# Two-layer modulated transformer: three attentions and two routed expert feed-forward stages

A Trainium2 kernel in Tile, and a series of changes to it. Each change is traced through the code, then its result is given.

The kernel runs eight batches of 512 tokens through two layers, with `xs[b]` holding each batch in SBUF for the later stages and `spill` and `spill2` keeping copies in DRAM. In `attention2` the main loop goes over `b`, `sg`, `pr` and `i`; between the score blocks it steps generators from `side`, so projections, `output`, the next `prologue`, `gating` and `by_expert` are traced among the attention work. `gating` saves `xs[b]` to `spill2[b]`, normalises it in place and picks experts; `experts1` then multiplies sorted rows by the weights in `wall`, and `combine` gathers the results by indirect DMA and adds them into `acc`. Data dependencies are taken from the traced order, and each tile waits for a slot of its tag at its first write. In the expert loop only the PE is held to code order, by `tc.manual_schedule(engines={mybir.EngineType.PE})`.

## The inputs

The reference program's inputs, by name, type and shape:

~~~text
L0_attn_hidden_states: float32 [8, 512, 256]
L0_attn_w_qkv: float32 [256, 384]
L0_attn_k_pos: float32 [8, 16, 8]
L0_attn_v_pos: float32 [8, 16, 8]
L0_attn_k_cw1: float32 [128, 128]
L0_attn_k_cb1: float32 [128]
L0_attn_k_cw2: float32 [128, 8]
L0_attn_k_cb2: float32 [8]
L0_attn_v_cw1: float32 [128, 128]
L0_attn_v_cb1: float32 [128]
L0_attn_v_cw2: float32 [128, 8]
L0_attn_v_cb2: float32 [8]
L0_attn_mem_ck: float32 [8, 1, 8]
L0_attn_mem_cv: float32 [8, 1, 8]
L0_attn_w_gate: float32 [256, 96]
L0_attn_b_gate: float32 [96]
L0_attn_w_out: float32 [256, 256]
L0_ffn_gate_weight: float32 [32, 128, 256]
L0_ffn_up_weight: float32 [32, 128, 256]
L0_ffn_down_weight: float32 [32, 256, 128]
L0_ffn_topk_idx: int32 [2048, 4]
L0_ffn_topk_weight: float32 [2048, 4]
L0_c: float32 [8, 256]
L0_wmod: float32 [256, 1536]
L1_attn_c_attn_w: float32 [256, 768]
L1_attn_c_attn_b: float32 [768]
L1_attn_c_proj_w: float32 [256, 256]
L1_attn_c_proj_b: float32 [256]
L1_attn_cam_gate: float32 [128]
L1_attn_cam_w0: float32 [1]
L1_attn_cam_w1: float32 [1]
L1_ffn_ln_w: float32 [256]
L1_ffn_ff_ln_w: float32 [256]
L1_ffn_wq: float32 [256, 2048]
L1_ffn_wk: float32 [256, 512]
L1_ffn_wv: float32 [256, 512]
L1_ffn_wo: float32 [2048, 256]
L1_ffn_wg: float32 [256, 16]
L1_ffn_w1: float32 [16, 256, 256]
L1_ffn_w3: float32 [16, 256, 256]
L1_ffn_w2: float32 [16, 256, 256]
L1_c: float32 [8, 256]
L1_wmod: float32 [256, 1536]
~~~

## The kernel

This version passes the check below. Parts that the changes do not touch are left out, as marked.

~~~python
from contextlib import ExitStack
import numpy as np
import concourse.bass as bass
import concourse.tile as tile
from concourse import mybir
from concourse.masks import make_identity
from concourse._compat import with_exitstack
F32 = mybir.dt.float32
I32 = mybir.dt.int32
BF16 = mybir.dt.bfloat16
U32 = mybir.dt.uint32
AF = mybir.ActivationFunctionType
ALU = mybir.AluOpType
AX = mybir.AxisListType
PSUM = bass.MemoryType.PSUM
P = 128
B, S, D = 8, 512, 256
NT = S // P
NEG = -1.0e30
BIG = 3.0e38
EPS = 1e-5
H0, KV0, G0, DH0 = 32, 8, 4, 8
BLK = 16
NBLK = S // BLK
WIN = 64
# ... lines 26 to 32 left out
GROUPS = [range(0, B - 2), range(B - 2, B)]
# ... lines 34 to 73 left out
def laid_out(x):
# ... lines 75 to 85 left out
    a["pos"] = np.tile(np.concatenate(pos, axis=1), (P // BLK, 1))
    a["cw1"] = np.stack([np.tile(x[f"L0_attn_{n}_cw1"].reshape(BLK, DH0, P), (P // BLK, 1, 1)) for n in "kv"], axis=1)
    a["cb1"] = np.stack([x[f"L0_attn_{n}_cb1"] for n in "kv"], axis=1)
    a["kcw2"] = np.tile(x["L0_attn_k_cw2"], (1, 16))
    a["kcb2"] = np.tile(x["L0_attn_k_cb2"], 16)[:, None]
    a["vcw2"] = np.tile(x["L0_attn_v_cw2"], (1, G0))
    a["vcb2"] = np.tile(x["L0_attn_v_cb2"], G0)[None, :]
# ... lines 93 to 98 left out
    def chunks(m):
        return m.reshape(m.shape[0], 2, P, m.shape[2]).transpose(0, 2, 1, 3).reshape(m.shape[0], P, -1)
# ... lines 101 to 121 left out
def program(ctx: ExitStack, tc: tile.TileContext, a: dict, out: bass.AP):
    nc = tc.nc
    turn = [0]
    def evac(o, i, pattern="VA"):
        turn[0] += 1
        if pattern[turn[0] % len(pattern)] == "V":
            nc.vector.tensor_copy(o, i)
        else:
            nc.scalar.copy(o, i)
    def load(pool, name, src=None, shape=None):
        src = a[name] if src is None else src
        t = pool.tile(list(shape or src.shape), src.dtype, name=name, tag=name)
        nc.sync.dma_start(t, src)
        return t
    def load_k(pool, name, queue=None):
        src = a[name]
        t = pool.tile([P, src.shape[0] // P, src.shape[1]], F32, name=name, tag=name)
        (queue or nc.sync).dma_start(t, src.rearrange("(k p) m -> p k m", p=P))
        return t
    def load_rows(pool, name):
        n = a[name].shape[1]
        t = pool.tile([P, n], F32, name=name, tag=name)
        nc.sync.dma_start(t, a[name].to_broadcast([P, n]))
        return t
    keep = ctx.enter_context(tc.tile_pool(name="keep", bufs=1))
    dp = ctx.enter_context(tc.tile_pool(name="dram", bufs=1, space=bass.MemoryType.DRAM))
    spill = [dp.tile([P, NT, D], F32, name=f"spill{b}", tag=f"spill{b}") for b in range(B)]
    spill2 = [dp.tile([P, NT, D], F32, name=f"spill2{b}", tag=f"spill2{b}") for b in range(B)]
    xs, ex = [], {}
    ident = keep.tile([P, P], F32, name="ident", tag="ident")
    make_identity(nc, ident)
    mhalf = keep.tile([P, NT], F32, name="mhalf", tag="mhalf")
# ... lines 154 to 156 left out
    none = keep.tile([P, 1], F32, name="none", tag="none")
    nc.gpsimd.memset(none, 0.0)
    ones_b = keep.tile([P, P], BF16, name="ones_b", tag="ones_b")
    nc.gpsimd.memset(ones_b, 1.0)
    lowtri_b = keep.tile([P, P], BF16, name="lowtri_b", tag="lowtri_b")
    nc.gpsimd.memset(lowtri_b, 1.0)
    nc.gpsimd.affine_select(lowtri_b, lowtri_b, pattern=[[-1, P]], compare_op=ALU.is_ge, fill=0.0, base=0, channel_multiplier=1)
    rows1 = [[dp.tile([n * P, D], F32, name=f"rows1_{w}{g}", tag=f"rows1_{w}{g}") for w in "xy"] for g, n in enumerate(R1)]
# ... lines 165 to 169 left out
    with tc.tile_pool(name="modw", bufs=2) as mw, tc.tile_pool(name="modp", bufs=2, space=PSUM) as mp:
        for n in ("L0", "L1"):
            cT = mw.tile([P, 2, B], F32, name="cT", tag="cT")
            nc.sync.dma_start(cT, a[f"{n}_cT"].rearrange("(k p) b -> p k b", p=P))
            wm = mw.tile([P, 2, 6 * D], F32, name="wm", tag="wm")
            nc.sync.dma_start(wm, a[f"{n}_wmod"].rearrange("(k p) m -> p k m", p=P))
            sc = mw.tile([P, 2, B], F32, name="sc", tag="sc")
            nc.scalar.activation(sc, cT, AF.Silu)
            mt = keep.tile([P, 12, B], F32, name=f"modt_{n}", tag=f"modt_{n}")
            pt = mp.tile([P, 12, B], F32, name="pmt", tag="pmt")
# ... lines 180 to 185 left out
            mr = mw.tile([B, 6 * D], F32, name="modr", tag="modr")
            for j in range(3):
                pr = mp.tile([B, 512], F32, name="pmr", tag="pmr")
# ... lines 189 to 193 left out
            for j in (2, 5):
                v = mr[:, j * D:(j + 1) * D]
                sg = mw.tile([B, D], F32, name="sg", tag="sg")
                nc.vector.tensor_scalar(sg, v, 0.0, 2.0, ALU.is_ge, ALU.mult)
                ab = mw.tile([B, D], F32, name="ab", tag="ab")
# ... lines 199 to 202 left out
            md = dp.tile([B, 6 * D], F32, name=f"modr_{n}", tag=f"modr_{n}")
            nc.sync.dma_start(md, mr)
            mod_r.append(md)
    def mod_rows(layer, b, first, n, pool, name):
        t = pool.tile([P, n * D], F32, name=name, tag=name)
        nc.sync.dma_start(t, mod_r[layer][b:b + 1, first * D:(first + n) * D].to_broadcast([P, n * D]))
        return t
    def rsqrt(pool, v, name):
        r = pool.tile([P, NT], F32, name=name, tag=name)
        nc.gpsimd.tensor_scalar(r, v, EPS, None, ALU.add)
        nc.gpsimd.tensor_tensor(r, r, mhalf, ALU.pow)
        return r
    def layer_norm(pool, xb):
        st = pool.tile([P, NT, 6], F32, name="ln_st", tag="ln_st")
        mv = pool.tile([P, NT, 2], F32, name="ln_mv", tag="ln_mv")
        for i in range(NT):
            nc.vector.bn_stats(st[:, i, :], xb[:, i, :])
            nc.vector.bn_aggr(mv[:, i, :], st[:, i, :])
        r = rsqrt(pool, mv[:, :, 1], "ln_r")
        xn = pool.tile([P, NT, D], F32, name="xn", tag="xn")
        for i in range(NT):
            nc.vector.tensor_scalar(xn[:, i, :], xb[:, i, :], mv[:, i, 0:1], r[:, i:i + 1], ALU.subtract, ALU.mult)
        return xn
    def features_first(xn, hT, psum, scale, shift=None):
        for k in range(2):
            pt = psum.tile([P, 512], F32, name="pT", tag="T")
            for i in range(NT):
                nc.tensor.transpose(pt[:, i * P:(i + 1) * P], xn[:, i, k * P:(k + 1) * P], ident)
            if shift is None:
                nc.vector.tensor_scalar(hT[:, k, :], pt, scale[k], None, ALU.mult)
            else:
                nc.vector.tensor_scalar(hT[:, k, :], pt, scale[k], shift[k], ALU.mult, ALU.add)
    def modulated(layer, half, b):
        mt, j = mod_t[layer], 6 * half
        return [mt[:, j + 2 + k, b:b + 1] for k in range(2)], [mt[:, j + k, b:b + 1] for k in range(2)]
    def attention0():
        with ExitStack() as cx:
            cp = cx.enter_context(tc.tile_pool(name="a0c", bufs=1))
            pS = cx.enter_context(tc.tile_pool(name="a0S", bufs=7, space=PSUM))
            pO = cx.enter_context(tc.tile_pool(name="a0O", bufs=1, space=PSUM))
# ... lines 243 to 248 left out
            nsin0 = cp.tile([P, NT, 4], F32, name="nsin0", tag="nsin0")
            nc.vector.tensor_scalar(nsin0, sin0, -1.0, None, ALU.mult)
            m1000 = cp.tile([P, 1], F32, name="m1000", tag="m1000")
            nc.gpsimd.memset(m1000, -1000.0)
            mb = cp.tile([P, 5, P], BF16, name="mb", tag="mb")
            idb = cp.tile([P, P], BF16, name="idb", tag="idb")
            nc.vector.tensor_copy(idb, ident)
            OWN, OLD, OLD0, WM, WM0 = range(5)
            NX = 5
            XA = [cp.tile([P, 2, G0, 4, 32], F32, name=f"XA{n}", tag=f"XA{n}") for n in range(NX)]
            XB = cp.tile([P, 2, G0, 4, 32], F32, name="XB", tag="XB")
            for t in XA + [XB]:
                nc.gpsimd.memset(t, 0.0)
            XK = [cp.tile([P, 2, 2, 4, 32], F32, name=f"XK{n}", tag=f"XK{n}") for n in range(2)]
            with tc.tile_pool(name="a0t", bufs=1) as tp:
# ... lines 264 to 267 left out
            KT = [cp.tile([P, 2, 2, 64 + S], F32, name=f"KT{n}", tag=f"KT{n}") for n in range(2)]
            V0 = [cp.tile([P, NT, 8, 48], F32, name=f"V0{n}", tag=f"V0{n}") for n in range(2)]
            V1 = [cp.tile([P, NT, 8, 32], F32, name=f"V1{n}", tag=f"V1{n}") for n in range(2)]
            VC = [cp.tile([P, 2, 4, 32], F32, name=f"VC{n}", tag=f"VC{n}") for n in range(2)]
# ... lines 272 to 278 left out
            wk = cx.enter_context(tc.tile_pool(name="a0w", bufs=2))
            wk1 = cx.enter_context(tc.tile_pool(name="a0w1", bufs=1))
            pp = cx.enter_context(tc.tile_pool(name="a0p", bufs=8))
            def bank(name):
                return pS.tile([P, 512], F32, name=name, tag="S")
            def rows(hq, w=32):
                return slice(32 * hq, 32 * hq + w)
            state = {}
            def prologue(b):
                st = state[b] = {}
                xb = st["x"] = wk.tile([P, NT, D], F32, name="xb", tag="xb")
                nc.sync.dma_start(xb, a["x"][b].rearrange("(i p) d -> p i d", p=P))
                xn = layer_norm(wk1, xb)
                hT = wk1.tile([P, 2, S], F32, name="hT", tag="hT")
# ... lines 293 to 300 left out
                qs = st["qs"] = wk1.tile([P, 2, S], F32, name="qs", tag="qs")
# ... lines 302 to 308 left out
                kvp = wk1.tile([P, NT, P], F32, name="kvp", tag="kvp")
                gt = st["gt"] = wk.tile([P, NT, 2, 16, 3], F32, name="gt", tag="gt")
                for i in range(NT):
# ... lines 312 to 314 left out
                    r1 = wk.tile([P, 40, 4, 2], F32, name="r1", tag="r1")
                    r2 = wk.tile([P, 40, 4, 2], F32, name="r2", tag="r2")
# ... lines 317 to 344 left out
                for w in range(2):
                    xk = wk1.tile([P, NT, DH0, KV0, 8], F32, name="xk", tag="xk")
# ... lines 347 to 359 left out
                    hw = wk1.tile([P, KV0, NBLK], F32, name="hid", tag=f"hid{w}")
# ... lines 361 to 367 left out
                bc = st["bc"] = wk1.tile([P, 2, 16, NBLK], F32, name="bc", tag="bc")
# ... lines 369 to 371 left out
                ckr = wk1.tile([P, 2, 4, NBLK], F32, name="ckr", tag="ckr")
# ... lines 373 to 383 left out
                cv = wk1.tile([P, 2, 4, DH0], F32, name="cv", tag="cv")
# ... lines 385 to 391 left out
            def choose(b, i):
# ... lines 393 to 398 left out
                def turned(x, name, bufs, act=True):
                    o = wk.tile([P, 2, G0, P], F32, name=name, tag=name, bufs=bufs)
                    for hh in range(2):
                        pt = bank("pt")
                        for g in range(G0):
                            nc.tensor.transpose(pt[:, g * P:(g + 1) * P], x[:, hh, g].rearrange("p q s -> p (q s)"), ident)
                        nc.scalar.copy(o[:, hh].rearrange("p g t -> p (g t)"), pt)
                    return o
                qT = turned(xa, "qT", 2)
                sc = wk1.tile([P, 2, G0, 4, NBLK], F32, name="sc", tag="sc")
# ... lines 409 to 416 left out
                mx = wk.tile([P, H0], F32, name="mx", tag="mx")
                nc.vector.tensor_reduce(mx, scn, AX.X, ALU.max)
                imp = wk1.tile([P, KV0, NBLK], F32, name="imp", tag="imp")
# ... lines 420 to 427 left out
                im = wk.tile([P, KV0], F32, name="im", tag="im")
                nc.vector.tensor_reduce(im, imp, AX.X, ALU.max)
                nc.vector.tensor_scalar(im, im, 0.25, -1000.0, ALU.mult, ALU.max)
                ie = wk1.tile([P, KV0, NBLK], F32, name="ie", tag="ie")
                nc.vector.scalar_tensor_tensor(ie, imp, 0.25, im.unsqueeze(2).to_broadcast([P, KV0, NBLK]), ALU.mult, ALU.subtract)
                nc.scalar.activation(ie, ie, AF.Exp)
                thr = wk.tile([P, KV0], F32, name="thr", tag="thr")
# ... lines 435 to 439 left out
                if i:
                    m8 = wk.tile([P, KV0, 8], F32, name="m8", tag="m8")
                    top = wk1.tile([P, KV0, NBLK], F32, name="top", tag="top")
# ... lines 443 to 447 left out
                rep = wk1.tile([P, KV0, nb], F32, name="rep", tag="rep")
# ... lines 449 to 453 left out
                bm = wk1.tile([P, 2, G0, 4, nb], F32, name="bm", tag="bm")
                old = wk.tile([P, 2, G0, 4], F32, name="old", tag="old")
# ... lines 456 to 490 left out
                bw = wk1.tile([P, H0, nw], F32, name="bw", tag="bw")
                nc.gpsimd.tensor_tensor(bw, bmn[:, :, nb - nw:], band[:, 12 - nw:].unsqueeze(1).to_broadcast([P, H0, nw]), ALU.add)
                mw = wk.tile([P, H0], F32, name="mw", tag="mw")
# ... lines 494 to 501 left out
                mfn = wk.tile([P, 2, G0, 4], F32, name="mfn", tag="mfn")
# ... lines 503 to 517 left out
            def attend(b, i):
# ... lines 519 to 522 left out
                ao = wk.tile([P, 2, 16, DH0], F32, name="ao", tag="ao")
                pending = []
                def epilogue(hh, po):
                    so = wk1.tile([P, G0, P], F32, name="so", tag="so")
# ... lines 527 to 531 left out
                    rs = wk.tile([P, 16, 3], F32, name="rs", tag="rs")
                    nc.vector.reciprocal(rs, o[:, :, :, 8])
                    nc.vector.tensor_tensor(rs, rs, st["gt"][:, i, hh], ALU.mult)
                    tm = wk.tile([P, 16, 3, DH0], F32, name="tm", tag="tm")
# ... lines 536 to 538 left out
                    if hh:
# ... lines 540 to 543 left out
                        aT = wk.tile([P, 2, P], F32, name="aT", tag="aT")
# ... lines 545 to 548 left out
                        ty = wk.tile([P, D], F32, name="ty", tag="ty")
                        nc.vector.tensor_tensor(ty, py[:, :D], st["ga"], ALU.mult)
                        nc.gpsimd.tensor_tensor(st["x"][:, i, :], st["x"][:, i, :], ty, ALU.add)
                        nc.sync.dma_start(spill[b][:, i, :], st["x"][:, i, :])
                def values(hh, j, pe, po):
                    if j is None:
                        nc.tensor.matmul(po, vc[:, hh].rearrange("p q s -> p (q s)"), ecT[:, hh].rearrange("p g t -> p (g t)"), start=True, stop=False, skip_group_check=True)
# ... lines 556 to 566 left out
                def flush():
                    while pending:
                        f, *args = pending.pop(0)
                        f(*args)
                for hh in range(2):
                    po = None
                    for j in list(range(i + 1)) + [-1]:
# ... lines 574 to 597 left out
                        for hq in range(4):
                            e = pp.tile([P, 512], F32, name="e", tag="e")
# ... lines 600 to 602 left out
                        if po is None:
                            po = pO.tile([P, 512], F32, name="po", tag="O")
# ... lines 605 to 610 left out
            def interleave(*gens):
                gens = [g for g in gens if g is not None]
                while gens:
                    for g in list(gens):
                        if next(g, StopIteration) is StopIteration:
                            gens.remove(g)
# ... lines 617 to 623 left out
    def ffn0():
        with ExitStack() as cx:
            cp = cx.enter_context(tc.tile_pool(name="f0c", bufs=1))
            wk = cx.enter_context(tc.tile_pool(name="f0w", bufs=2))
            wp = cx.enter_context(tc.tile_pool(name="f0e", bufs=3))
            pg = cx.enter_context(tc.tile_pool(name="f0g", bufs=2, space=PSUM))
            po = cx.enter_context(tc.tile_pool(name="f0o", bufs=2, space=PSUM))
            pT = cx.enter_context(tc.tile_pool(name="f0T", bufs=2, space=PSUM))
            nt = B0 * NT
            ti = cp.tile([P, nt, K0], I32, name="ti", tag="ti")
            nc.sync.dma_start(ti, a["tki"].rearrange("(n p) k -> p n k", p=P))
            tw = cp.tile([P, nt, K0], F32, name="tw", tag="tw")
            nc.sync.dma_start(tw, a["tkw"].rearrange("(n p) k -> p n k", p=P))
            tf = cp.tile([P, nt, K0], F32, name="tf", tag="tf")
            nc.vector.tensor_copy(tf, ti)
            wexp = cp.tile([P, nt, E0], F32, name="wexp", tag="wexp")
            full = [P, nt, E0]
            for k in range(K0):
                dst = wexp if k == 0 else wk.tile(full, F32, name="wtmp", tag="wtmp")
# ... lines 643 to 647 left out
            for b in range(B0):
                xn = layer_norm(wk, xs[b])
                hT = cp.tile([P, 2, S], F32, name=f"f0h{b}", tag=f"f0h{b}")
                features_first(xn, hT, pT, *modulated(0, 1, b))
                hTs.append(hT)
                ys.append(cp.tile([P, NT, D], F32, name=f"f0y{b}", tag=f"f0y{b}"))
            for e in range(E0):
                we = wp.tile([P, 768], F32, name="we", tag="we")
                nc.sync.dma_start(we, a["we0"][e])
                for b in range(B0):
                    g = pg.tile([P, 512], F32, name="g", tag="g")
                    u = pg.tile([P, 512], F32, name="u", tag="u")
# ... lines 660 to 662 left out
                    sg = wk.tile([P, S], F32, name="sg", tag="sg", bufs=3)
                    nc.scalar.activation(sg, g, AF.Silu)
                    nc.vector.tensor_tensor(sg, sg, u, ALU.mult)
                    for i in range(NT):
                        if i % 2 == 0:
                            o = po.tile([P, 2, D], F32, name="o", tag="o")
# ... lines 669 to 680 left out
    def attention1():
        with ExitStack() as cx:
            cp = cx.enter_context(tc.tile_pool(name="a1c", bufs=1))
            wk = cx.enter_context(tc.tile_pool(name="a1w", bufs=2))
            hp = cx.enter_context(tc.tile_pool(name="a1h", bufs=3))
            pmm = cx.enter_context(tc.tile_pool(name="a1mm", bufs=3, space=PSUM))
            pS = cx.enter_context(tc.tile_pool(name="a1S", bufs=2, space=PSUM))
            pT = cx.enter_context(tc.tile_pool(name="a1T", bufs=3, space=PSUM))
# ... lines 689 to 691 left out
            lw = cp.tile([P, 1], F32, name="lw", tag="lw")
# ... lines 693 to 697 left out
            def probabilities(lhs, rhs, dst):
                for i in range(NT):
                    ti = slice(i * P, (i + 1) * P)
                    ps = pS.tile([P, 512], F32, name="ps", tag="S")
                    for k, (l, r) in enumerate(zip(lhs, rhs)):
                        nc.tensor.matmul(ps, l[:, ti], r, start=k == 0, stop=k == len(lhs) - 1)
                    nm = hp.tile([P, 2], F32, name="nm", tag="nm")
                    nc.vector.tensor_reduce(nm[:, 0:1], ps, AX.X, ALU.max, negate=True)
                    nc.vector.tensor_scalar(nm[:, 0:1], nm[:, 0:1], SC1, None, ALU.mult)
                    pr = hp.tile([P, S], F32, name="pr", tag="pr")
# ... lines 708 to 710 left out
                    pt = pT.tile([P, 512], F32, name="pt", tag="T")
# ... lines 712 to 714 left out
            for b in range(B):
                xb = xs[b]
                xn = layer_norm(wk, xb)
                hT = wk.tile([P, 2, S], F32, name="hT", tag="hT")
                features_first(xn, hT, pT, *modulated(1, 0, b))
                ga = mod_rows(1, b, 2, 1, wk, "ga")
                qk = wk.tile([P, 4, S], F32, name="qk", tag="qk")
                for c in range(4):
                    pq = pmm.tile([P, 512], F32, name="pq", tag="mm")
# ... lines 724 to 726 left out
                vt = wk.tile([P, NT, D], F32, name="vt", tag="vt")
                for i in range(NT):
                    pv = pmm.tile([P, 512], F32, name="pv", tag="mm")
# ... lines 730 to 732 left out
                prT = wk.tile([P, NT, S], F32, name="prT", tag="prT")
                probabilities([qk[:, 0, :]], [qk[:, 2, :]], prT)
                px = pmm.tile([P, 512], F32, name="px", tag="mm")
                for j in range(NT):
                    nc.tensor.matmul(px, vt[:, j, :P], prT[:, j, :], start=j == 0, stop=j == NT - 1)
                th = wk.tile([P, S], F32, name="th", tag="th")
                nc.scalar.activation(th, px, AF.Tanh, scale=camg)
                nc.vector.scalar_tensor_tensor(th, th, lw, qk[:, 0, :], ALU.mult, ALU.add)
                prT = wk.tile([P, NT, S], F32, name="prT", tag="prT")
                probabilities([th, qk[:, 1, :]], [qk[:, 2, :], qk[:, 3, :]], prT)
                cT = wk.tile([P, 2, S], F32, name="cT", tag="cT")
                for k in range(2):
                    px = pmm.tile([P, 512], F32, name="px", tag="mm")
# ... lines 746 to 748 left out
                for i in range(NT):
                    py = pmm.tile([P, 512], F32, name="py", tag="mm")
                    for k in range(2):
                        nc.tensor.matmul(py[:, :D], cT[:, k, i * P:(i + 1) * P], cpw[:, k, :], start=k == 0, stop=k == 1)
                    ty = wk.tile([P, D], F32, name="ty", tag="ty")
# ... lines 754 to 756 left out
    def mean_square(pool, src, name):
        ms = pool.tile([P, NT], F32, name=name, tag=name)
        for i in range(NT):
            sq = pool.tile([P, D], F32, name="sq", tag="sq")
            nc.vector.tensor_tensor_reduce(
                out=sq, in0=src[:, i, :], in1=src[:, i, :], scale=1.0 / D, scalar=0.0,
                op0=ALU.mult, op1=ALU.add, accum_out=ms[:, i:i + 1],
            )
        return ms
    def rms_norm(pool, src, bufs=None):
        r = rsqrt(pool, mean_square(pool, src, "rms_m"), "rms_r")
        xn = pool.tile([P, NT, D], F32, name="xn", tag="xn", bufs=bufs)
        for i in range(NT):
            nc.vector.tensor_scalar(xn[:, i, :], src[:, i, :], r[:, i:i + 1], None, ALU.mult)
        return xn
    def attention2():
        with ExitStack() as cx:
            cp = cx.enter_context(tc.tile_pool(name="a2c", bufs=1))
            wk = cx.enter_context(tc.tile_pool(name="a2w", bufs=1))
            w2 = cx.enter_context(tc.tile_pool(name="a2v", bufs=2))
            pS = cx.enter_context(tc.tile_pool(name="a2S", bufs=3, space=PSUM))
            pT = cx.enter_context(tc.tile_pool(name="a2T", bufs=2, space=PSUM))
            pav = cx.enter_context(tc.tile_pool(name="a2av", bufs=2, space=PSUM))
            pmm = cx.enter_context(tc.tile_pool(name="a2mm", bufs=1, space=PSUM))
            wk2, wv2, wq2, wo2 = (load_k(cp, n) for n in ("wk2", "wv2", "wq2", "wo2"))
            cos2, sin2, caus = (load(cp, n) for n in ("cos2", "sin2", "caus"))
            VT = [cp.tile([P, NT, 4, 3, DH2], F32, name=f"VT{n}", tag=f"VT{n}") for n in range(2)]
# ... lines 784 to 786 left out
            def rotated(w, col, hT, dst):
                tc_ = w2.tile([P, 2, S], F32, name="tc", tag="tc")
                ts_ = w2.tile([P, 2, S], F32, name="ts", tag="ts", bufs=1)
                for c in range(2):
                    pq = pmm.tile([P, 512], F32, name="pq", tag="mm")
# ... lines 792 to 802 left out
            def prologue(b):
                st = state[b] = {}
                h1 = xs[b]
                nc.sync.dma_start(spill[b], h1)
                xn = layer_norm(wk, h1)
                mr = mod_rows(1, b, 3, 2, wk, "mr")
                nc.gpsimd.tensor_tensor(h1, xn, mr[:, D:].unsqueeze(1).to_broadcast([P, NT, D]), ALU.mult)
                nc.gpsimd.tensor_tensor(h1, h1, mr[:, :D].unsqueeze(1).to_broadcast([P, NT, D]), ALU.add)
                yield
                hn = rms_norm(wk, h1)
                hT = st["hT"] = w2.tile([P, 2, S], F32, name="hT", tag="hT")
                features_first(hn, hT, pT, [lnw[:, 0, k:k + 1] for k in range(2)])
                yield
                st["k"] = []
                yield from keys(b, 0)
                yield from queries(b, 0)
                vt = VT[b % 2]
                for i in range(NT):
                    pv = pmm.tile([P, 512], F32, name="pv", tag="mm")
                    for k in range(2):
                        nc.tensor.matmul(pv, hT[:, k, i * P:(i + 1) * P], wv2[:, k, :], start=k == 0, stop=k == 1)
                    nc.scalar.copy(vt[:, i, :, 0:3:2, :], pv.rearrange("p (a h d) -> p a h d", a=4, h=2))
                    yield
            def keys(b, s):
                kT = w2.tile([P, 2, S], F32, name="kT", tag="kT")
                rotated(wk2, 256 * s, state[b]["hT"], kT)
                state[b]["k"].append(kT)
                yield
            def queries(b, sg):
                qT = state[b]["q", sg] = w2.tile([P, 2, S], F32, name="qT", tag="qT")
                rotated(wq2, sg * 256, state[b]["hT"], qT)
                yield
            def scores(b, sg, pr, i, PT):
                qT, kT = state[b]["q", sg], state[b]["k"][sg // 4]
                n = P * (i + 1)
                ps = [pS.tile([P, 512], F32, name="ps", tag="S") for _ in range(2)]
# ... lines 839 to 842 left out
                nm = w2.tile([P, 2], F32, name="nm", tag="nm", bufs=4)
                for h in range(2):
                    lf = w2.tile([P, S], F32, name="lf", tag="lf", bufs=5)
# ... lines 846 to 849 left out
                    nc.scalar.activation(lf[:, :n], lf[:, :n], AF.Exp, scale=-1.0, bias=nm[:, h:h + 1])
                    lfs.append(lf)
                return lfs
            def turn(i, lfs, PT):
                ti = slice(i * P, (i + 1) * P)
                for h in range(2):
                    pt = pT.tile([P, 512], F32, name="pt", tag="T")
                    for j in range(i + 1):
                        nc.tensor.transpose(pt[:, j * P:(j + 1) * P], lfs[h][:, j * P:(j + 1) * P], ident)
                    evac(PT[h][:, :i + 1, ti], pt[:, :P * (i + 1)].rearrange("p (j q) -> p j q", j=i + 1), "A")
            def values(b, sg, pr, h, PT, half, po):
                v = VT[b % 2][:, :, 2 * (sg // 4) + pr, h:h + 2, :].rearrange("p j o d -> p j (o d)")
                for j in (2 * half, 2 * half + 1):
                    nc.tensor.matmul(po[:, j * P:], v[:, j], PT[h][:, j, j * P:], start=j == 0, stop=j == NT - 1)
            def divide(h, po, oT):
                rows, other = (slice(64 * h, 64 * h + 64), slice(64 - 64 * h, 128 - 64 * h))
                sm = w2.tile([P, S], F32, name="sm", tag="sm", bufs=1)
                nc.vector.reciprocal(sm[rows, :], po[other, :])
                nc.vector.tensor_tensor(oT[rows, :], po[rows, :], sm[rows, :], ALU.mult)
            def output(b, sg, oTs):
                for i in range(0, NT, 2):
                    py = pmm.tile([P, 2, D], F32, name="py", tag="mm")
                    for u in range(2):
                        for c in range(4):
                            nc.tensor.matmul(py[:, u, :], oTs[c][:, (i + u) * P:(i + u + 1) * P], wo2[:, 2 * (sg - 1) + c, :], start=c == 0, stop=c == 3)
                    nc.vector.tensor_tensor(xs[b][:, i:i + 2, :], xs[b][:, i:i + 2, :], py, ALU.add)
                    yield
            for _ in prologue(0):
                pass
            def pair(name):
                return w2.tile([P, NT, S], F32, name=name, tag="PT", bufs=4).rearrange("p n t -> p (n t)")
            def after(b):
                yield from gating(b, wk, w2.tile([P, 2, S], F32, name="hf", tag="ts", bufs=1), (pT, "T"), (pmm, "mm"))
                for gi, g in enumerate(GROUPS):
                    if b == g[-1]:
                        yield from by_expert(gi, wk, pair, (pmm, "mm"))
            last, oTs, side, ready = None, [], [], None
            for b in range(B):
                for sg in range(8):
                    if sg < 7:
                        side.insert(0, queries(b, sg + 1))
                    if sg == 2:
                        side.insert(0, keys(b, 1))
                    if sg == 4 and b + 1 < B:
                        side.append(prologue(b + 1))
                    for pr in range(2):
                        PT = [w2.tile([P, NT, S], F32, name="PT", tag="PT", bufs=4) for _ in range(2)]
                        for i in range(NT):
                            lfs = scores(b, sg, pr, i, PT)
                            if last:
                                lb, lsg, lpr, lPT = last
                                h, half = i // 2, i % 2
                                if i == 0:
                                    oT = w2.tile([P, S], F32, name="oT", tag="oT", bufs=5)
                                    oTs.append(oT)
                                if half == 0:
                                    po = pav.tile([P, 512], F32, name="po", tag="av")
                                values(lb, lsg, lpr, h, lPT, half, po)
                                if half:
                                    divide(h, po, oT)
                                if i == 3 and lpr == 1 and lsg % 2:
                                    side.append(output(lb, lsg, oTs))
                                    oTs = []
                                    if lsg == 7:
                                        side.append(after(lb))
                            if side and next(side[0], StopIteration) is StopIteration:
                                side.pop(0)
                            if ready:
                                turn(*ready)
                            ready = (i, lfs, PT)
                        turn(*ready)
                        ready = None
                        last = (b, sg, pr, PT)
                    while side and (sg == 7 or len(side) > 2):
                        if next(side[0], StopIteration) is StopIteration:
                            side.pop(0)
            lb, lsg, lpr, lPT = last
            oT = w2.tile([P, S], F32, name="oT", tag="oT", bufs=5)
            for h in range(2):
                po = pav.tile([P, 512], F32, name="po", tag="av")
                for half in range(2):
                    values(lb, lsg, lpr, h, lPT, half, po)
                divide(h, po, oT)
            for _ in output(lb, lsg, oTs + [oT]):
                pass
    def gating(b, pool, hT, psT, psm):
        x2 = xs[b]
        nc.scalar.dma_start(spill2[b], x2)
        yield
        r = rsqrt(pool, mean_square(pool, x2, "rms_m"), "rms_r")
        yield
        for i in range(NT):
            nc.vector.scalar_tensor_tensor(x2[:, i, :], x2[:, i, :], r[:, i:i + 1], ex["lnw"], ALU.mult, ALU.mult)
        yield
        for k in range(2):
            pt = psT[0].tile([P, 512], F32, name="pT", tag=psT[1])
            for i in range(NT):
                nc.tensor.transpose(pt[:, i * P:(i + 1) * P], x2[:, i, k * P:(k + 1) * P], ident)
            nc.scalar.copy(hT[:, k, :], pt)
            yield
        pl = psm[0].tile([P, 512], F32, name="pl", tag=psm[1])
        for i in range(NT):
            for k in range(2):
                nc.tensor.matmul(pl[:, i * E1:(i + 1) * E1], hT[:, k, i * P:(i + 1) * P], ex["wg"][:, k, :], start=k == 0, stop=k == 1)
        lg = pool.tile([P, NT, E1], F32, name="lg", tag="lg")
        nc.vector.tensor_copy(lg, pl[:, :NT * E1].rearrange("p (i e) -> p i e", i=NT))
        m8 = pool.tile([P, NT, 8], F32, name="m8", tag="m8")
        i8 = pool.tile([P, NT, 8], U32, name="i8", tag="i8")
        for i in range(NT):
            nc.vector.max(m8[:, i, :], lg[:, i, :])
            nc.vector.max_index(i8[:, i, :], m8[:, i, :], lg[:, i, :])
        for gi, g in enumerate(GROUPS):
            if b in g:
                n0 = (b - g[0]) * NT
                nc.vector.tensor_copy(ex["fi"][gi][:, n0:n0 + NT, :], i8[:, :, :K1])
        gs = ex["gates"][:, b * NT:(b + 1) * NT, :]
        nc.vector.tensor_tensor(gs, m8[:, :, :K1], m8[:, :, 0:1].to_broadcast([P, NT, K1]), ALU.subtract)
        nc.scalar.activation(gs, gs, AF.Exp)
        yield
        gr = pool.tile([P, NT], F32, name="gr", tag="gr")
        nc.vector.tensor_reduce(gr, gs, AX.X, ALU.add)
        nc.vector.reciprocal(gr, gr)
        nc.vector.tensor_tensor(gs, gs, gr.unsqueeze(2).to_broadcast([P, NT, K1]), ALU.mult)
        yield
    def by_expert(gi, pool, big, psm):
        g, fi, pu, ne = GROUPS[gi], ex["fi"][gi], ex["pu"][gi], E1
        nt = len(g) * NT
        ng = K1 * nt
        c = ne * ng
# ... lines 979 to 987 left out
        for o in range(0, c, 512):
            m = min(512, c - o)
            pr = psm[0].tile([P, 512], F32, name="pr", tag=psm[1])
# ... lines 991 to 994 left out
        end = pool.tile([P, 4, ne], F32, name="end", tag="end")
        ci = pool.tile([P, ne], I32, name="ci", tag="ci")
        nc.vector.tensor_copy(end[:, 0, :], cum.rearrange("p (e g) -> p e g", e=ne)[:, :, ng - 1])
        for o in range(0, c, 512):
            m = min(512, c - o)
            pq = psm[0].tile([P, 512], F32, name="pq", tag=psm[1])
# ... lines 1001 to 1013 left out
        cmp = pool.tile([P, ne], F32, name="cmp", tag="cmp")
        te = pool.tile([P, 1], F32, name="te", tag="te")
# ... lines 1016 to 1018 left out
        pt = psm[0].tile([P, 512], F32, name="pte", tag=psm[1])
# ... lines 1020 to 1043 left out
    def experts1():
        with ExitStack() as cx:
            cp = cx.enter_context(tc.tile_pool(name="f1c", bufs=1))
            rp = cx.enter_context(tc.tile_pool(name="f1r", bufs=4))
            pg = cx.enter_context(tc.tile_pool(name="f1g", bufs=3, space=PSUM))
            po = cx.enter_context(tc.tile_pool(name="f1o", bufs=2, space=PSUM))
            pT = cx.enter_context(tc.tile_pool(name="f1T", bufs=3, space=PSUM))
            hf = cp.tile([P, 2, S], F32, name="hf", tag="hf")
            last = gating(B - 1, cp, hf, (pT, "T"), (po, "o"))
            next(last)
            wall = cp.tile([P, E1, 6 * D], F32, name="wall", tag="wall")
            for e in range(E1):
                nc.sync.dma_start(wall[:, e, :], a["we1"][e])
            for _ in last:
                pass
            ng = len(GROUPS[-1]) * NT * K1 * E1
            for _ in by_expert(len(GROUPS) - 1, cp, lambda n: cp.tile([P, ng], F32, name=n, tag=n), (po, "o")):
                pass
            st = {}
            def tokens(gi, t):
                xt = rp.tile([P, D], F32, name="xt", tag="xt", bufs=6)
                nc.sync.dma_start(xt, rows1[gi][0][t * P:(t + 1) * P, :])
                pt = pT.tile([P, 2, P], F32, name="pt", tag="T")
                for k in range(2):
                    nc.tensor.transpose(pt[:, k, :], xt[:, k * P:(k + 1) * P], ident)
                xT = st["x", gi, t] = rp.tile([P, 2, P], F32, name="xT", tag="xT")
                nc.vector.tensor_copy(xT, pt)
            def hidden(gi, t):
                e = st["e", gi, t] = nc.values_load(
                    ex["ti"][0:1, gi, t:t + 1], engines=(mybir.EngineType.PE,), min_val=0, max_val=E1 - 1,
                    skip_runtime_bounds_check_because="the experts are clipped to the last one")
                xT = st.pop(("x", gi, t))
                g = pg.tile([P, 512], F32, name="g", tag="g")
                for k in range(2):
                    nc.tensor.matmul(g, xT[:, k, :], wall[:, bass.ds(e, 1), k * 2 * D:(k + 1) * 2 * D], start=k == 0, stop=k == 1)
                sg = st["s", gi, t] = rp.tile([P, D], F32, name="sg", tag="sg")
                nc.scalar.activation(sg, g[:, :D], AF.Silu)
                nc.vector.tensor_tensor(sg, sg, g[:, D:], ALU.mult)
            def turned(gi, t):
                sg = st.pop(("s", gi, t))
                pt = pT.tile([P, 2, P], F32, name="pt", tag="T")
                for k in range(2):
                    nc.tensor.transpose(pt[:, k, :], sg[:, k * P:(k + 1) * P], ident)
                sT = st["t", gi, t] = rp.tile([P, 2, P], F32, name="sT", tag="sT")
                nc.scalar.copy(sT, pt)
            def outputs(gi, t):
                e, sT = st.pop(("e", gi, t)), st.pop(("t", gi, t))
                o = po.tile([P, 512], F32, name="o", tag="o")
                for k in range(2):
                    nc.tensor.matmul(o[:, :D], sT[:, k, :], wall[:, bass.ds(e, 1), (4 + k) * D:(5 + k) * D], start=k == 0, stop=k == 1)
                y = rp.tile([P, D], F32, name="y", tag="y")
                nc.scalar.copy(y, o[:, :D])
                nc.sync.dma_start(rows1[gi][1][t * P:(t + 1) * P, :], y)
            def combine(gi):
                g = GROUPS[gi]
                nt = len(g) * NT
                queue = []
                def add(acc, yk, b, i, k, last):
                    nc.vector.scalar_tensor_tensor(acc[:, i, :], yk, ex["gates"][:, b * NT + i, k:k + 1], acc[:, i, :], ALU.mult, ALU.add)
                    if last:
                        gb, xr = last
                        nc.vector.tensor_tensor(acc, acc, gb.unsqueeze(1).to_broadcast([P, NT, D]), ALU.mult)
                        nc.vector.tensor_tensor(acc, acc, xr, ALU.add)
                        nc.sync.dma_start(out[b].rearrange("(i p) d -> p i d", p=P), acc)
                for b in g:
                    gb = mod_rows(1, b, 5, 1, rp, "gb")
                    xr = rp.tile([P, NT, D], F32, name="xr", tag="xr", bufs=2)
                    acc = rp.tile([P, NT, D], F32, name="acc", tag="acc", bufs=2)
                    nc.scalar.dma_start(xr, spill[b])
                    nc.scalar.dma_start(acc, spill2[b])
                    for i in range(NT):
                        for k in range(K1):
                            q = k * nt + (b - g[0]) * NT + i
                            yk = rp.tile([P, D], F32, name="yk", tag="yk", bufs=14)
                            nc.gpsimd.indirect_dma_start(
                                out=yk, out_offset=None, in_=rows1[gi][1][:, :], in_offset=bass.IndirectOffsetOnAxis(ap=ex["pu"][gi][:, q:q + 1], axis=0))
                            queue.append((acc, yk, b, i, k, (gb, xr) if i == NT - 1 and k == K1 - 1 else None))
                            if len(queue) > 10:
                                add(*queue.pop(0))
                            yield
                for q in queue:
                    add(*q)
            order = [(gi, t) for gi in range(len(GROUPS)) for t in range(R1[gi])]
            rest = None
            with tc.manual_schedule(engines={mybir.EngineType.PE}):
                for n in range(-2, len(order) + 2):
                    if 0 <= n + 2 < len(order):
                        tokens(*order[n + 2])
                    if 0 <= n < len(order):
                        hidden(*order[n])
                    if 0 <= n - 1 < len(order):
                        turned(*order[n - 1])
                    if 0 <= n - 2 < len(order):
# ... lines 1137 to 1139 left out
                        elif rest:
                            for _ in range(2 + n % 2):
                                next(rest, None)
                for _ in rest:
                    pass
# ... lines 1145 to 1148 left out
    xp = ctx.enter_context(tc.tile_pool(name="xs", bufs=1))
    for b in range(B):
        xs.append(xp.tile([P, NT, D], F32, name=f"x{b}", tag=f"x{b}"))
        nc.scalar.dma_start(xs[b], spill[b])
    ex["wg"], ex["lnw"] = load_k(xp, "wg2"), load_rows(xp, "lnwr")
    ex["gates"] = xp.tile([P, B * NT, K1], F32, name="gates", tag="gates")
    ex["fi"] = [xp.tile([P, len(g) * NT, K1], F32, name=f"fi{n}", tag=f"fi{n}") for n, g in enumerate(GROUPS)]
    ex["pu"] = [xp.tile([P, len(g) * NT * K1], U32, name=f"pu{n}", tag=f"pu{n}") for n, g in enumerate(GROUPS)]
    ex["ti"] = xp.tile([1, len(GROUPS), P], I32, name="ti", tag="ti")
# ... lines 1158 to 1161 left out
def build(arrays):
    import concourse.bacc as bacc
    nc = bacc.Bacc("TRN2", target_bir_lowering=False, num_devices=1)
    aps = {
        name: nc.dram_tensor(f"in_{name}", v.shape, mybir.dt.from_np(v.dtype), kind="ExternalInput").ap()
        for name, v in arrays.items()
    }
    out = nc.dram_tensor("out_0", (B, S, D), F32, kind="ExternalOutput").ap()
    with tile.TileContext(nc) as tc:
        program(tc, aps, out)
    return nc
def kernel(**inputs):
    from concourse.bass_utils import run_bass_kernel_spmd as run
    arrays = {**laid_out({k: np.asarray(v) for k, v in inputs.items()}), **shape_constants()}
    nc = build(arrays)
    r = run(nc, [{f"in_{k}": v for k, v in arrays.items()}], core_ids=[0])
    return r.results[0]["out_0"]
~~~

## The check

Each version is built for the chip and then run in the instruction-level simulator with its race detector on. The run must end, and the outputs must be finite and agree with the reference within bounds. A version can fail by a data race (a PSUM bank conflict among them), a semaphore race, a deadlock, NaN or inf, wrong values, a read of memory that it has not written, or a refusal by the build. The simulator fills memory that was never written with NaN and refuses most reads of bytes that still belong to an earlier tile. Tile gives a tile its slot at its first write; tiles of one tag take their slots in the order in which the code first writes them, while other ready work may be reordered; a deadlock over slots is found when the kernel is built.

## Change 1, to the kernel above

~~~diff
--- before.py
+++ after.py
@@ -883,7 +883,7 @@
                 for gi, g in enumerate(GROUPS):
                     if b == g[-1]:
                         yield from by_expert(gi, wk, pair, (pmm, "mm"))
-            last, oTs, side, ready = None, [], [], None
+            last, oTs, side, slow, ready = None, [], [], [], None
             for b in range(B):
                 for sg in range(8):
                     if sg < 7:
@@ -911,9 +911,10 @@
                                     side.append(output(lb, lsg, oTs))
                                     oTs = []
                                     if lsg == 7:
-                                        side.append(after(lb))
-                            if side and next(side[0], StopIteration) is StopIteration:
-                                side.pop(0)
+                                        slow.append(after(lb))
+                            for todo in [side or slow] + [slow] * (i % 2):
+                                if todo and next(todo[0], StopIteration) is StopIteration:
+                                    todo.pop(0)
                             if ready:
                                 turn(*ready)
                             ready = (i, lfs, PT)
@@ -923,6 +924,9 @@
                     while side and (sg == 7 or len(side) > 2):
                         if next(side[0], StopIteration) is StopIteration:
                             side.pop(0)
+            while slow:
+                if next(slow[0], StopIteration) is StopIteration:
+                    slow.pop(0)
             lb, lsg, lpr, lPT = last
             oT = w2.tile([P, S], F32, name="oT", tag="oT", bufs=5)
             for h in range(2):
@@ -1114,11 +1118,11 @@
                     for i in range(NT):
                         for k in range(K1):
                             q = k * nt + (b - g[0]) * NT + i
-                            yk = rp.tile([P, D], F32, name="yk", tag="yk", bufs=14)
+                            yk = rp.tile([P, D], F32, name="yk", tag="yk", bufs=18)
                             nc.gpsimd.indirect_dma_start(
                                 out=yk, out_offset=None, in_=rows1[gi][1][:, :], in_offset=bass.IndirectOffsetOnAxis(ap=ex["pu"][gi][:, q:q + 1], axis=0))
                             queue.append((acc, yk, b, i, k, (gb, xr) if i == NT - 1 and k == K1 - 1 else None))
-                            if len(queue) > 10:
+                            if len(queue) > 14:
                                 add(*queue.pop(0))
                             yield
                 for q in queue:
@@ -1138,7 +1142,7 @@
                         if order[n - 2] == (0, R1[0] - 1):
                             rest = combine(0)
                         elif rest:
-                            for _ in range(2 + n % 2):
+                            for _ in range(2):
                                 next(rest, None)
                 for _ in rest:
                     pass
~~~

The change moves `after(lb)` from `side` to a new list `slow`, stepped beside `side` and drained after the loop, raises `yk` to 18 slots and the `queue` limit to 14, and takes two `rest` steps per turn. Two things are to be checked: whether `gating` reads `xs[b]` only after `output` has made its last add, and whether `hf` and `ts_` can take turns in the one `ts` slot.

`slow.append(after(lb))` runs beside `side.append(output(lb, lsg, oTs))`, at `i` 3 of `sg` 0, `pr` 0 in the next batch. There `i % 2` is 1, so the pass steps `output`, which adds blocks 0 and 1, and then `after`. `nc.scalar.dma_start(spill2[b], x2)` is thus traced before the add to blocks 2 and 3. The spill lacks that add, but this would show only in values, and the build fails earlier.

In `pr` 1, `slow` is stepped once at `i` 1, once at `i` 2 and twice at `i` 3. The last two steps write both halves of `hf`, which takes the one `ts` slot, and stop at the yield before `pl`. At `sg` 1, `queries` comes next: `rotated` needs `ts_` in that slot and two `pq` in the one `mm` slot.

In lines left out, `rotated` multiplies each `pq` into `ts_`, so the first `pq` is held until `ts_` has its slot. `ts_` waits for `hf`, `hf` for the `pl` matmuls, `pl` for the second `pq` ahead of it in `mm`, and that for the first. The circle closes.

Verdict: it deadlocks.

Result: the version deadlocked.

~~~text
DeadlockException: Deadlock detected!
Tile ln_mv_29025 (needed by I-29027, InstBNStatsAggregate from kernel.py::220) is waiting for a slot of tag 'ln_mv' (without tag= or offset=, a tile's tag is its name) of pool 'a2w' (bufs=1); all of that tag's slots are held by ln_mv_27004.
Tile mr_29042 (needed by I-29043, InstDMACopy from kernel.py::208) is waiting for a slot of tag 'mr' (without tag= or offset=, a tile's tag is its name) of pool 'a2w' (bufs=1); all of that tag's slots are held by mr_27021.
Tile ln_st_31045 (needed by I-31047, InstBNStats from kernel.py::219) is waiting for a slot of tag 'ln_st' (without tag= or offset=, a tile's tag is its name) of pool 'a2w' (bufs=1); all of that tag's slots are held by ln_st_29024.
[cut]
~~~

## Change 2, to the kernel above

~~~diff
--- before.py
+++ after.py
@@ -873,17 +873,19 @@
                         for c in range(4):
                             nc.tensor.matmul(py[:, u, :], oTs[c][:, (i + u) * P:(i + u + 1) * P], wo2[:, 2 * (sg - 1) + c, :], start=c == 0, stop=c == 3)
                     nc.vector.tensor_tensor(xs[b][:, i:i + 2, :], xs[b][:, i:i + 2, :], py, ALU.add)
+                    if b < B - 1 and sg == 7 and i == NT - 2:
+                        slow.append(after(b))
                     yield
             for _ in prologue(0):
                 pass
             def pair(name):
                 return w2.tile([P, NT, S], F32, name=name, tag="PT", bufs=4).rearrange("p n t -> p (n t)")
             def after(b):
-                yield from gating(b, wk, w2.tile([P, 2, S], F32, name="hf", tag="ts", bufs=1), (pT, "T"), (pmm, "mm"))
+                yield from gating(b, wk, lambda: w2.tile([P, 2, S], F32, name="hf", tag="ts", bufs=1), (pT, "T"), (pmm, "mm"))
                 for gi, g in enumerate(GROUPS):
                     if b == g[-1]:
                         yield from by_expert(gi, wk, pair, (pmm, "mm"))
-            last, oTs, side, ready = None, [], [], None
+            last, oTs, side, slow, ready = None, [], [], [], None
             for b in range(B):
                 for sg in range(8):
                     if sg < 7:
@@ -923,6 +925,9 @@
                     while side and (sg == 7 or len(side) > 2):
                         if next(side[0], StopIteration) is StopIteration:
                             side.pop(0)
+            while slow:
+                if next(slow[0], StopIteration) is StopIteration:
+                    slow.pop(0)
             lb, lsg, lpr, lPT = last
             oT = w2.tile([P, S], F32, name="oT", tag="oT", bufs=5)
             for h in range(2):
@@ -941,12 +946,12 @@
         for i in range(NT):
             nc.vector.scalar_tensor_tensor(x2[:, i, :], x2[:, i, :], r[:, i:i + 1], ex["lnw"], ALU.mult, ALU.mult)
         yield
+        hT = hT()
         for k in range(2):
             pt = psT[0].tile([P, 512], F32, name="pT", tag=psT[1])
             for i in range(NT):
                 nc.tensor.transpose(pt[:, i * P:(i + 1) * P], x2[:, i, k * P:(k + 1) * P], ident)
             nc.scalar.copy(hT[:, k, :], pt)
-            yield
         pl = psm[0].tile([P, 512], F32, name="pl", tag=psm[1])
         for i in range(NT):
             for k in range(2):
@@ -1049,7 +1054,7 @@
             po = cx.enter_context(tc.tile_pool(name="f1o", bufs=2, space=PSUM))
             pT = cx.enter_context(tc.tile_pool(name="f1T", bufs=3, space=PSUM))
             hf = cp.tile([P, 2, S], F32, name="hf", tag="hf")
-            last = gating(B - 1, cp, hf, (pT, "T"), (po, "o"))
+            last = gating(B - 1, cp, lambda: hf, (pT, "T"), (po, "o"))
             next(last)
             wall = cp.tile([P, E1, 6 * D], F32, name="wall", tag="wall")
             for e in range(E1):
@@ -1114,11 +1119,11 @@
                     for i in range(NT):
                         for k in range(K1):
                             q = k * nt + (b - g[0]) * NT + i
-                            yk = rp.tile([P, D], F32, name="yk", tag="yk", bufs=14)
+                            yk = rp.tile([P, D], F32, name="yk", tag="yk", bufs=20)
                             nc.gpsimd.indirect_dma_start(
                                 out=yk, out_offset=None, in_=rows1[gi][1][:, :], in_offset=bass.IndirectOffsetOnAxis(ap=ex["pu"][gi][:, q:q + 1], axis=0))
                             queue.append((acc, yk, b, i, k, (gb, xr) if i == NT - 1 and k == K1 - 1 else None))
-                            if len(queue) > 10:
+                            if len(queue) > 15:
                                 add(*queue.pop(0))
                             yield
                 for q in queue:
@@ -1138,7 +1143,7 @@
                         if order[n - 2] == (0, R1[0] - 1):
                             rest = combine(0)
                         elif rest:
-                            for _ in range(2 + n % 2):
+                            for _ in range(2):
                                 next(rest, None)
                 for _ in rest:
                     pass
~~~

The change queues `after(b)` on `slow` from the end of `output`, drains `slow` only after the batch loop, creates `hf` on demand, and alters the `yk`, `queue` and `rest` counts. Two things are to be checked: whether `gating` and `by_expert` can get their `PT` and `ts` slots while the last `lPT` awaits `values`, and whether every `after(b)` follows `output` and precedes `experts1`.

At `sg` 7 the loop `while side and (sg == 7 or len(side) > 2)` empties `side`, so no `rotated` is traced after the drain of `slow` begins, and `hf` can have the `ts` slot. `PT` has four slots. The pair before `lPT` was read by `values` in the last passes; the readers of `lPT` itself need `av`, `oT` and `sm`, none of which `slow` holds. The slots do not block.

`output` appends `after(b)` behind its last add into `xs[b]`, and the drain stands inside `attention2`. The diff, however, leaves `if lsg == 7:` with `side.append(after(lb))` in the loop. Batches 0 to 6 are therefore gated twice, once from `side` and again in the drain.

The first `gating` saves `xs[b]` in `spill2[b]` and then multiplies `x2` in place by `r` and `ex["lnw"]`. No line restores it. The second `nc.scalar.dma_start(spill2[b], x2)` overwrites the saved residual with normalised rows, and `combine` loads `acc` from there. Seven of eight batches come out wrong.

Verdict: it gives wrong values.

Result: the version gave wrong values.

~~~text
output 0 (8, 512, 256): relative error 3.344e+00 (under 2e-2 is asked for); farthest at (4, 101, 234): -485.27880859375 for -31.45498275756836
~~~

## Change 3, to the kernel above

This one passes the check and is taken as given; a later change starts from it.

~~~diff
--- before.py
+++ after.py
@@ -873,17 +873,19 @@
                         for c in range(4):
                             nc.tensor.matmul(py[:, u, :], oTs[c][:, (i + u) * P:(i + u + 1) * P], wo2[:, 2 * (sg - 1) + c, :], start=c == 0, stop=c == 3)
                     nc.vector.tensor_tensor(xs[b][:, i:i + 2, :], xs[b][:, i:i + 2, :], py, ALU.add)
+                    if b < B - 1 and sg == 7 and i == NT - 2:
+                        slow.append(after(b))
                     yield
             for _ in prologue(0):
                 pass
             def pair(name):
                 return w2.tile([P, NT, S], F32, name=name, tag="PT", bufs=4).rearrange("p n t -> p (n t)")
             def after(b):
-                yield from gating(b, wk, w2.tile([P, 2, S], F32, name="hf", tag="ts", bufs=1), (pT, "T"), (pmm, "mm"))
+                yield from gating(b, wk, lambda: w2.tile([P, 2, S], F32, name="hf", tag="ts", bufs=1), (pT, "T"), (pmm, "mm"))
                 for gi, g in enumerate(GROUPS):
                     if b == g[-1]:
                         yield from by_expert(gi, wk, pair, (pmm, "mm"))
-            last, oTs, side, ready = None, [], [], None
+            last, oTs, side, slow, ready = None, [], [], [], None
             for b in range(B):
                 for sg in range(8):
                     if sg < 7:
@@ -910,10 +912,9 @@
                                 if i == 3 and lpr == 1 and lsg % 2:
                                     side.append(output(lb, lsg, oTs))
                                     oTs = []
-                                    if lsg == 7:
-                                        side.append(after(lb))
-                            if side and next(side[0], StopIteration) is StopIteration:
-                                side.pop(0)
+                            for todo in [side or slow] + [slow] * (i % 2):
+                                if todo and next(todo[0], StopIteration) is StopIteration:
+                                    todo.pop(0)
                             if ready:
                                 turn(*ready)
                             ready = (i, lfs, PT)
@@ -923,6 +924,9 @@
                     while side and (sg == 7 or len(side) > 2):
                         if next(side[0], StopIteration) is StopIteration:
                             side.pop(0)
+            while slow:
+                if next(slow[0], StopIteration) is StopIteration:
+                    slow.pop(0)
             lb, lsg, lpr, lPT = last
             oT = w2.tile([P, S], F32, name="oT", tag="oT", bufs=5)
             for h in range(2):
@@ -941,12 +945,12 @@
         for i in range(NT):
             nc.vector.scalar_tensor_tensor(x2[:, i, :], x2[:, i, :], r[:, i:i + 1], ex["lnw"], ALU.mult, ALU.mult)
         yield
+        hT = hT()
         for k in range(2):
             pt = psT[0].tile([P, 512], F32, name="pT", tag=psT[1])
             for i in range(NT):
                 nc.tensor.transpose(pt[:, i * P:(i + 1) * P], x2[:, i, k * P:(k + 1) * P], ident)
             nc.scalar.copy(hT[:, k, :], pt)
-            yield
         pl = psm[0].tile([P, 512], F32, name="pl", tag=psm[1])
         for i in range(NT):
             for k in range(2):
@@ -1049,7 +1053,7 @@
             po = cx.enter_context(tc.tile_pool(name="f1o", bufs=2, space=PSUM))
             pT = cx.enter_context(tc.tile_pool(name="f1T", bufs=3, space=PSUM))
             hf = cp.tile([P, 2, S], F32, name="hf", tag="hf")
-            last = gating(B - 1, cp, hf, (pT, "T"), (po, "o"))
+            last = gating(B - 1, cp, lambda: hf, (pT, "T"), (po, "o"))
             next(last)
             wall = cp.tile([P, E1, 6 * D], F32, name="wall", tag="wall")
             for e in range(E1):
@@ -1114,11 +1118,11 @@
                     for i in range(NT):
                         for k in range(K1):
                             q = k * nt + (b - g[0]) * NT + i
-                            yk = rp.tile([P, D], F32, name="yk", tag="yk", bufs=14)
+                            yk = rp.tile([P, D], F32, name="yk", tag="yk", bufs=20)
                             nc.gpsimd.indirect_dma_start(
                                 out=yk, out_offset=None, in_=rows1[gi][1][:, :], in_offset=bass.IndirectOffsetOnAxis(ap=ex["pu"][gi][:, q:q + 1], axis=0))
                             queue.append((acc, yk, b, i, k, (gb, xr) if i == NT - 1 and k == K1 - 1 else None))
-                            if len(queue) > 10:
+                            if len(queue) > 15:
                                 add(*queue.pop(0))
                             yield
                 for q in queue:
@@ -1138,7 +1142,7 @@
                         if order[n - 2] == (0, R1[0] - 1):
                             rest = combine(0)
                         elif rest:
-                            for _ in range(2 + n % 2):
+                            for _ in range(2):
                                 next(rest, None)
                 for _ in rest:
                     pass
~~~

## Change 4, on top of change 3

~~~diff
--- before.py
+++ after.py
@@ -873,8 +873,6 @@
                         for c in range(4):
                             nc.tensor.matmul(py[:, u, :], oTs[c][:, (i + u) * P:(i + u + 1) * P], wo2[:, 2 * (sg - 1) + c, :], start=c == 0, stop=c == 3)
                     nc.vector.tensor_tensor(xs[b][:, i:i + 2, :], xs[b][:, i:i + 2, :], py, ALU.add)
-                    if b < B - 1 and sg == 7 and i == NT - 2:
-                        slow.append(after(b))
                     yield
             for _ in prologue(0):
                 pass
@@ -912,9 +910,10 @@
                                 if i == 3 and lpr == 1 and lsg % 2:
                                     side.append(output(lb, lsg, oTs))
                                     oTs = []
-                            for todo in [side or slow] + [slow] * (i % 2):
-                                if todo and next(todo[0], StopIteration) is StopIteration:
-                                    todo.pop(0)
+                                    if lsg == 7:
+                                        side.append(after(lb))
+                            if side and next(side[0], StopIteration) is StopIteration:
+                                side.pop(0)
                             if ready:
                                 turn(*ready)
                             ready = (i, lfs, PT)
@@ -951,6 +950,7 @@
             for i in range(NT):
                 nc.tensor.transpose(pt[:, i * P:(i + 1) * P], x2[:, i, k * P:(k + 1) * P], ident)
             nc.scalar.copy(hT[:, k, :], pt)
+            yield
         pl = psm[0].tile([P, 512], F32, name="pl", tag=psm[1])
         for i in range(NT):
             for k in range(2):
@@ -1118,7 +1118,7 @@
                     for i in range(NT):
                         for k in range(K1):
                             q = k * nt + (b - g[0]) * NT + i
-                            yk = rp.tile([P, D], F32, name="yk", tag="yk", bufs=20)
+                            yk = rp.tile([P, D], F32, name="yk", tag="yk", bufs=14)
                             nc.gpsimd.indirect_dma_start(
                                 out=yk, out_offset=None, in_=rows1[gi][1][:, :], in_offset=bass.IndirectOffsetOnAxis(ap=ex["pu"][gi][:, q:q + 1], axis=0))
                             queue.append((acc, yk, b, i, k, (gb, xr) if i == NT - 1 and k == K1 - 1 else None))
~~~

The change returns `after(lb)` to `side` behind `output`, restores the yield between the halves of `hT`, and lowers `yk` to 14 slots while the `queue` limit stays 15. Two things are to be checked: whether each `yk` gather can obtain a slot given when `add` releases earlier ones, and whether `hf` can be filled and read when `queries` or `keys` needs `ts` between its halves.

The append to `queue` precedes the test against 15, so 16 entries are traced before the first `add`, against 14 `yk` slots. Gather 15 needs the slot of tile 1, whose `add` stands after gather 16 in the code. That `add` reads tile 1, `ex["gates"]` and `acc`; none of them comes from gathers 15 or 16. It runs on the Vector engine, and only the PE is under `tc.manual_schedule`, so it is ready work that can go ahead of gather 15. The slot is freed after that read, and the gather follows.

`after(lb)` stands on `side` behind `output`. In `sg` 0, `pr` 1, the passes give the second step of `output`, its end, the spill and `r`. In `sg` 1, `queries` takes `i` 0 and 1 of `pr` 0; `gating` multiplies at `i` 2 and writes half 0 of `hf` at `i` 3. In `pr` 1, half 1 comes at `i` 0 and the `pl` matmuls at `i` 1.

The next `queries` and `keys` are inserted at `sg` 2. No `ts_` or `pq` is traced between half 0 of `hf` and the `pl` matmuls, so the yield opens no circle.

Verdict: it passes the check.

Result: the version passed the check.

## Change 5, to the kernel above

This one passes the check and is taken as given; a later change starts from it.

~~~diff
--- before.py
+++ after.py
@@ -1114,7 +1114,7 @@
                     for i in range(NT):
                         for k in range(K1):
                             q = k * nt + (b - g[0]) * NT + i
-                            yk = rp.tile([P, D], F32, name="yk", tag="yk", bufs=14)
+                            yk = rp.tile([P, D], F32, name="yk", tag="yk", bufs=18)
                             nc.gpsimd.indirect_dma_start(
                                 out=yk, out_offset=None, in_=rows1[gi][1][:, :], in_offset=bass.IndirectOffsetOnAxis(ap=ex["pu"][gi][:, q:q + 1], axis=0))
                             queue.append((acc, yk, b, i, k, (gb, xr) if i == NT - 1 and k == K1 - 1 else None))
~~~

## Change 6, on top of change 5

~~~diff
--- before.py
+++ after.py
@@ -1118,7 +1118,7 @@
                             nc.gpsimd.indirect_dma_start(
                                 out=yk, out_offset=None, in_=rows1[gi][1][:, :], in_offset=bass.IndirectOffsetOnAxis(ap=ex["pu"][gi][:, q:q + 1], axis=0))
                             queue.append((acc, yk, b, i, k, (gb, xr) if i == NT - 1 and k == K1 - 1 else None))
-                            if len(queue) > 10:
+                            if len(queue) > 14:
                                 add(*queue.pop(0))
                             yield
                 for q in queue:
~~~

The change raises the limit at which `combine` starts to pop `queue` from 10 to 14, with `yk` at 18 slots. Two things are to be checked: whether the gathers waiting in `queue` never need more `yk` slots than the tag has, and whether `acc`, `xr` and `gb` of each batch can be released in time for later batches when `add` comes later.

Each pass of the inner loop appends one tuple and pops one once `len(queue) > 14`. At most 15 tuples are in `queue`, and the sixteenth gather is traced after the first `add`. `yk` has 18 slots and its count is not touched, so the pool keeps the size it has in the version it starts from. Fifteen tiles fit in 18 slots, and no gather waits for an `add` that stands behind it in the code.

A batch makes one `gb`, one `xr` and one `acc`; `xr` and `acc` have two slots, `gb` has the four of `rp`. They are released by the batch's last `add`, which multiplies by `gb`, adds `xr` and stores `acc` to `out[b]`. `queue` is popped from the front, so the adds of a batch need its own gathers, its own loads and `ex["gates"]`, all traced before any load of a later batch.

The loads of the third batch wait for the first batch's slots, and that batch finishes without them. The final `for q in queue:` traces what remains. The waits run one way only.

Verdict: it passes the check.

Result: the version passed the check.

## Change 7, to the kernel above

~~~diff
--- before.py
+++ after.py
@@ -1118,7 +1118,7 @@
                             nc.gpsimd.indirect_dma_start(
                                 out=yk, out_offset=None, in_=rows1[gi][1][:, :], in_offset=bass.IndirectOffsetOnAxis(ap=ex["pu"][gi][:, q:q + 1], axis=0))
                             queue.append((acc, yk, b, i, k, (gb, xr) if i == NT - 1 and k == K1 - 1 else None))
-                            if len(queue) > 10:
+                            if len(queue) > 20:
                                 add(*queue.pop(0))
                             yield
                 for q in queue:
~~~

The change raises the limit at which `combine` starts to pop `queue` from 10 to 20 and leaves `yk` at 14 slots. Two things are to be checked: whether a gather that needs a `yk` slot can get one when the `add` that releases it is written later in the code, and whether the two slots each of `acc` and `xr` suffice for the batches in `queue`.

The append stands before `len(queue) > 20`, so 21 gathers are traced before the first `add`, against 14 `yk` slots. Gather 15 needs the slot of tile 1, and the `add` that reads tile 1 stands after gather 21. This `add` uses tile 1, `ex["gates"]` and `acc`, and nothing that gathers 15 to 21 write. It runs on the Vector engine, while `tc.manual_schedule` fixes only the PE. It is ready once gather 1 and the load of `acc` are done, so it can be placed before gather 15, which then takes the released slot; gather 16 follows the second `add` in the same way.

A batch takes one `acc` and one `xr`, two slots each, so the third batch waits for the first. Those slots are freed by the first batch's last `add` and its DMA to `out[b]`. `yk` slots are given in code order, so all gathers of the first batch come ahead of those of the third, and its adds use its own `yk`, `acc`, `xr` and `gb`, and `ex["gates"]`.

The first batch therefore finishes without the third. No wait leads back to a tile that is waiting.

Verdict: it passes the check.

Result: the version passed the check.

## Change 8, to the kernel above

~~~diff
--- before.py
+++ after.py
@@ -1118,7 +1118,7 @@
                             nc.gpsimd.indirect_dma_start(
                                 out=yk, out_offset=None, in_=rows1[gi][1][:, :], in_offset=bass.IndirectOffsetOnAxis(ap=ex["pu"][gi][:, q:q + 1], axis=0))
                             queue.append((acc, yk, b, i, k, (gb, xr) if i == NT - 1 and k == K1 - 1 else None))
-                            if len(queue) > 10:
+                            if len(queue) > 17:
                                 add(*queue.pop(0))
                             yield
                 for q in queue:
~~~

The change raises the limit at which `combine` starts to pop `queue` from 10 to 17 and leaves `yk` at 14 slots. Two things are to be checked: whether `acc`, `xr` and `gb` can pass from one batch to a later one while adds are still queued, and whether each `yk` gather can obtain its slot given where the releasing `add` stands in the code.

`acc` and `xr` have two slots and `gb` four, and every batch of a group makes one of each. The third batch's loads of `acc` and `xr` need the slots that the first holds until its last `add` has multiplied by `gb`, added `xr` and stored to `out[b]`. Up to 17 tuples stay queued between passes, so those adds can be traced after the third batch's loads. They read `yk` tiles gathered earlier, `ex["gates"]` and their own `acc`, `xr` and `gb`. None depends on a later batch, so the slots pass on in batch order.

The append precedes the test, so 18 gathers are traced before the first `add`, with 14 `yk` slots. Gathers 15 to 18 need the slots of tiles 1 to 4. The four adds that read those tiles stand behind gather 18 in the code, but they wait for gathers 1 to 4, `ex["gates"]` and the load of `acc`, and for no later gather.

Adds run on the Vector engine, and only the PE is held to code order there. The scheduler can place each `add` ahead of the gather that needs its slot, and a slot is handed on only after the read. No circle forms.

Verdict: it passes the check.

Result: the version passed the check.
